# A change to a kernel

A Trainium2 kernel in raw Bass. Each change is traced through the code before it is run; then its result is given, and at the end why.

## The inputs

From the reference program:

~~~python
kernel_name = 'mk_seq_postln_d1_jaxref_r8_e93d8a'
~~~

The reference program's inputs, by name, type and shape:

~~~text
L0_attn_x: float32 [2, 2048, 128]
L0_attn_W_in: float32 [128, 512]
L0_attn_conv_w: float32 [256, 1, 4]
L0_attn_conv_b: float32 [256]
L0_attn_W_x: float32 [256, 33]
L0_attn_A_log: float32 [256, 16]
L0_attn_D_param: float32 [256]
L0_attn_dt_bias: float32 [256]
L0_attn_W_out: float32 [256, 128]
L0_ffn_w_gate: float32 [352, 128]
L0_ffn_w_up: float32 [352, 128]
L0_ffn_w_down: float32 [128, 352]
~~~

## The kernel

This version passes the check below.

~~~python
from contextlib import ExitStack
import concourse.bass as bass
from concourse import mybir
F32 = mybir.dt.float32
BF16 = mybir.dt.bfloat16
I32 = mybir.dt.int32
ALU = mybir.AluOpType
ACT = mybir.ActivationFunctionType
AX_X = mybir.AxisListType.X
P = 128
T = 512
TT = T // P
DM = 128
NH = 2
DI = NH * P
NS = 16
NTAP = 4
HALO = NTAP - 1
FI = 352
FJ = -(-FI // P)
FP = FJ * P
QB = 16
XBLK = TT * DM // QB
HBLK = TT * FI // QB
WCOLS = 2 * FP + FI
EPS = 1e-5
EXPONENT = 0x7F800000
HALF_BIT = 0x00400000
MAGIC = float(2 ** 22)
SHRINK = 1.0 + 2.0 ** -22
N_DECAY, N_DRIVE, N_H, N_CROW, N_PROD = 4, 4, 4, 4, 4
VEC_STATES = (13, 15)
PAIRED = (2, 8)
LOOK = 2
LAG = 2
WARM_UP = 18
WARM_UP_MORE = 5
HID_STEPS = (1, 2, 3, 4, 5, 6, 7, 10)
HID_PLACES = ((3, 0), (3, 1), (3, 2), (4, 0), (4, 1), (4, 2), (5, 0), (8, 0))
X1_PLACES = ((10, 2), (10, 2), (10, 2), (10, 2), (11, 0), (11, 1), (11, 2), (12, 2))
WEIGHT_PLACES = ((5, 0), (5, 1), (5, 2), (6, 0), (6, 2), (7, 0), (7, 2), (8, 0), (8, 2), (9, 2))
NORM1_PLACES = ((6, 1), (6, 2), (7, 0))
NORM2_PLACES = ((12, 2), (12, 2), (12, 2))
KEEP_LAG = 3
class Chunk:
    def __init__(self, block, side):
        self.block, self.side = block, side
        self.i = block * 2 + side
    def next(self):
        return Chunk(self.block, 1) if self.side == 0 else Chunk(self.block + 1, 0)
    def prev(self):
        return Chunk(self.block - 1, 1) if self.side == 0 else Chunk(self.block, 0)
def is_chunk(c, i):
    return isinstance(c.i, int) and c.i == i
def due(count):
    return not isinstance(count, int) or count > 0
def mamba_ffn_program(nc, x, W_in, conv_w, conv_b, W_x, A_log, D_param, dt_bias, W_out,
                      w_gate, w_up, w_down, eye, selector, out):
    n_seq, seq_len, _ = x.shape
    n_chunks = n_seq * seq_len // T
    assert n_seq == 2 and seq_len % T == 0 and n_chunks % 2 == 0
    ctx = ExitStack()
    with ctx:
        def sb(name, shape, dt=F32):
            return ctx.enter_context(nc.sbuf_tensor(name, shape, dt))
        def bank(name):
            return ctx.enter_context(nc.psum_tensor(name, [P, T], F32))
        def sem(name):
            return ctx.enter_context(nc.semaphore(name))
        ident = sb("ident", [P, P])
        sel = sb("sel", [3 * 2 * NS, 2 * NS, P], BF16)
        w_in = sb("w_in", [P, 2 * DI])
        taps_bc = sb("taps_bc", [P, DI, NTAP])
        w_conv = sb("w_conv", [P, NTAP, DI])
        conv_bias = sb("conv_bias", [P, NH])
        w_x = sb("w_x", [P, NH, 2 * NS + 1])
        w_dt = sb("w_dt", [P, NH, P])
        a_neg = sb("a_neg", [P, NH, NS])
        d_skip = sb("d_skip", [P, NH])
        dt_b = sb("dt_b", [P, NH])
        w_out = sb("w_out", [P, NH, DM])
        gate_t = sb("gate_t", [P, FP])
        up_t = sb("up_t", [P, FP])
        down_t = sb("down_t", [P, FJ, DM])
        zeros = sb("zeros", [P, T], BF16)
        minus_half = sb("minus_half", [P, TT])
        eps = sb("eps", [P, TT])
        minus_one = sb("minus_one", [P, TT])
        x_rows = sb("x_rows", [P, 2, TT, DM])
        x_t = sb("x_t", [P, 2, HALO + T])
        xc = sb("xc", [P, 2, NH, T])
        silu_z = sb("silu_z", [P, 2, NH, T])
        bc_rest = sb("bc_rest", [2 * NS, T])
        bc_mid = sb("bc_mid", [2 * NS, T], BF16)
        bc_parts = sb("bc_parts", [3 * 2 * NS, 2, T], BF16)
        dt_in = sb("dt_in", [P, NH, T])
        dt_e = sb("dt_e", [P, NH, T])
        dt = sb("dt", [P, 2, NH, T])
        u = sb("u", [P, 2, NH, T])
        decay = sb("decay", [P, N_DECAY, NH, T])
        drive = sb("drive", [P, N_DRIVE, NH, T])
        h = sb("h", [P, N_H, NH, T])
        c_row = sb("c_row", [P, N_CROW, T])
        prod = sb("prod", [P, N_PROD, NH, T])
        state = sb("state", [P, 2, NH, NS])
        y_gated = sb("y_gated", [P, NH, T])
        x_res = sb("x_res", [P, TT, DM])
        s1_rows = sb("s1_rows", [P, TT, DM])
        s2_rows = sb("s2_rows", [P, TT, DM])
        stats = sb("stats", [P, TT, 6])
        wait_carrier = sb("wait_carrier", [P, 1])
        mean_var = sb("mean_var", [P, 2, TT, 2])
        minus_mean = sb("minus_mean", [P, 2, TT])
        rstd = sb("rstd", [P, 2, TT])
        shift = sb("shift", [P, 2, TT])
        x1 = sb("x1", [P, 2, TT, DM])
        q_scale = sb("q_scale", [P, HBLK])
        q_inv = sb("q_inv", [P, HBLK])
        q_n = sb("q_n", [P, TT * FI])
        q_m = sb("q_m", [P, TT * FI])
        x1_q = sb("x1_q", [P, TT, DM])
        x1_qt = sb("x1_qt", [P, T])
        gate = sb("gate", [P, TT, FI])
        hid = sb("hid", [P, TT, FI])
        w_raw = gate[:, :, :].rearrange("p t f -> p (t f)")[:, 0:WCOLS]
        w_quant = hid[:, :, :].rearrange("p t f -> p (t f)")[:, 0:3 * FP]
        hid_q = sb("hid_q", [P, TT, FP])
        hid_qt = sb("hid_qt", [P, FJ, T])
        out_rows = sb("out_rows", [P, TT, DM])
        b_bank = [bank(f"b_bank{i}") for i in range(2)]
        c_bank = bank("c_bank")
        y_bank = [bank(f"y_bank{i}") for i in range(NH)]
        w_bank = [bank(f"w_bank{i}") for i in range(3)]
        loaded = sem("loaded")
        loaded_ffn = sem("loaded_ffn")
        zeros_ready = sem("zeros_ready")
        ws_pool = sem("ws_pool")
        ws_vec = sem("ws_vec")
        ws_act = sem("ws_act")
        ws_pe = sem("ws_pe")
        x_in = [sem(f"x_in{i}") for i in range(2)]
        x_turned = sem("x_turned")
        halo_moved = sem("halo_moved")
        xt_ready = sem("xt_ready")
        conv_done = sem("conv_done")
        xc_ready = sem("xc_ready")
        z_done = sem("z_done")
        z_ready = sem("z_ready")
        bc_done = sem("bc_done")
        bc_hi = sem("bc_hi")
        bc_r1 = sem("bc_r1")
        bc_mi = sem("bc_mi")
        bc_ready = sem("bc_ready")
        r_done = sem("r_done")
        v_ready = sem("v_ready")
        sp_abs = sem("sp_abs")
        sp_exp = sem("sp_exp")
        sp_ln = sem("sp_ln")
        dt_ready = sem("dt_ready")
        u_ready = sem("u_ready")
        b_rep = sem("b_rep")
        c_rep = sem("c_rep")
        c_ready = sem("c_ready")
        decay_ready = sem("decay_ready")
        drive_ready = sem("drive_ready")
        h_ready = sem("h_ready")
        state_kept = sem("state_kept")
        pool_prod = sem("pool_prod")
        vec_prod = sem("vec_prod")
        paired = sem("paired")
        summed = sem("summed")
        skip_ready = sem("skip_ready")
        y_out = sem("y_out")
        y_ready = sem("y_ready")
        xr_in = sem("xr_in")
        o_done = sem("o_done")
        res1 = sem("res1")
        bn1 = sem("bn1")
        mv1 = sem("mv1")
        var1 = sem("var1")
        mean1 = sem("mean1")
        rstd1 = sem("rstd1")
        shift1 = sem("shift1")
        x1_ready = sem("x1_ready")
        qx = sem("qx")
        qx_turned = sem("qx_turned")
        qxt_ready = sem("qxt_ready")
        gate_done = sem("gate_done")
        up_done = sem("up_done")
        gate_ready = sem("gate_ready")
        hid_ready = sem("hid_ready")
        qh = sem("qh")
        qh_turned = sem("qh_turned")
        qht_ready = sem("qht_ready")
        down_done = sem("down_done")
        res2 = sem("res2")
        bn2 = sem("bn2")
        mv2 = sem("mv2")
        var2 = sem("var2")
        mean2 = sem("mean2")
        rstd2 = sem("rstd2")
        shift2 = sem("shift2")
        rows_ready = sem("rows_ready")
        stored = sem("stored")
        def steps(c, s):
            return c.i * NS + (s + 1)
        def by_vector(c, s):
            return is_chunk(c, n_chunks - 1) and s in VEC_STATES
        def pool_prods(c, s):
            return c.i * NS + sum(not by_vector(c, t) for t in range(s + 1))
        def vec_prods(c, s):
            return sum(by_vector(c, t) for t in range(s + 1))
        def pairs(c, s):
            return c.i * len(PAIRED) + sum(t <= s for t in PAIRED)
        def back(c, s, n):
            s -= n
            while s < 0:
                c, s = c.prev(), s + NS
            if isinstance(c.i, int) and c.i < 0:
                return None
            return c, s
        def ahead(c, s, n):
            s += n
            while s >= NS:
                c, s = c.next(), s - NS
            return c, s
        up_bank = (w_bank[1], w_bank[2], w_bank[0], w_bank[1])
        gate_bank = (w_bank[0], w_bank[1], w_bank[2], w_bank[0])
        turn_qh_bank = (w_bank[2],) * FJ
        conv_bank = z_bank = (w_bank[0], w_bank[1])
        bc_bank, r_bank, turn_x_bank, turn_qx_bank = w_bank[0], w_bank[1], w_bank[2], w_bank[2]
        out_bank, down_bank = w_bank[2], w_bank[0]
        last_turn_qh_bank = (b_bank[0], b_bank[1], c_bank)
        last_down_bank = y_bank[1]
        def run(eng, body, tail):
            half = n_chunks // 2
            body(Chunk(-1, 1), True, False, False, False)
            body(Chunk(0, 0), True, True, False, False)
            body(Chunk(0, 1), True, True, True, False)
            body(Chunk(1, 0), True, True, True, True)
            with eng.Fori(1, half - 1, 1) as j:
                body(Chunk(j, 1), True, True, True, True)
                body(Chunk(j + 1, 0), True, True, True, True)
            body(Chunk(half - 1, 1), False, True, True, True)
            tail(Chunk(half - 1, 1), Chunk(half - 1, 0))
        n_loads, n_loads_ffn = 8, 7
        block = ctx.enter_context(nc.Block())
        @block.sync
        def _(sp):
            def load(dst, src, slow=False, to=loaded):
                sp.dma_start(dst, src, allow_slow_non_contiguous=slow).then_inc(to, 16)
            def load_rows(k):
                if due(k.i - 1):
                    sp.wait_ge(x_turned, k.i - 1)
                sp.dma_start(x_rows[:, k.side], rows_of(x, k)).then_inc(x_in[k.side], 16)
            def store(k):
                sp.wait_ge(rows_ready, k.i + 1)
                sp.dma_start(rows_of(out, k), out_rows[:, :, :]).then_inc(stored, 16)
            def rows_of(t, k):
                return t[k.side, bass.ds(k.block * T, T), :].rearrange("(t p) d -> p t d", p=P)
            load_rows(Chunk(0, 0))
            load(ident[:, :], eye)
            load(taps_bc[:, :, :], conv_w.rearrange("d o k -> o d k").broadcast_to([P, DI, NTAP]))
            load(w_in[:, :], W_in)
            load(conv_bias[:, :], conv_b.rearrange("(h p) -> p h", p=P), slow=True)
            load(w_x[:, :, :], W_x.rearrange("(h p) n -> p h n", p=P))
            load(dt_b[:, :], dt_bias.rearrange("(h p) -> p h", p=P), slow=True)
            load(a_neg[:, :, :], A_log.rearrange("(h p) n -> p h n", p=P))
            load(sel[:, :, :], selector)
            load_rows(Chunk(0, 1))
            load(d_skip[:, :], D_param.rearrange("(h p) -> p h", p=P), slow=True, to=loaded_ffn)
            load(w_out[:, :, :], W_out.rearrange("(h p) n -> p h n", p=P), to=loaded_ffn)
            load(w_raw[:, 2 * FP:WCOLS], w_down, to=loaded_ffn)
            sp.wait_ge(ws_pool, 5)
            full = FI // P * P
            for n, w in enumerate((w_gate, w_up)):
                load(w_raw[:, n * FP:n * FP + full].rearrange("p (j d) -> p j d", d=DM),
                     w[0:full, :].rearrange("(j p) d -> p j d", p=P), to=loaded_ffn)
                load(w_raw[0:FI - full, n * FP + full:(n + 1) * FP], w[full:FI, :], to=loaded_ffn)
            def body(c, A, B, C, D):
                n, m, q = c.next(), c.prev(), c.prev().prev()
                if A and due(n.i - 1):
                    load_rows(n)
                if C:
                    if due(m.i):
                        sp.wait_ge(res1, m.i)
                    sp.dma_start(x_res[:, :, :], rows_of(x, m)).then_inc(xr_in, 16)
                if D and not is_chunk(q, 0):
                    store(q.prev())
            def tail(m, q):
                sp.wait_ge(res1, m.i)
                sp.dma_start(x_res[:, :, :], rows_of(x, m)).then_inc(xr_in, 16)
                store(q.prev())
                store(q)
                store(m)
            run(sp, body, tail)
            sp.wait_ge(stored, 16 * (n_chunks + 1))
        @block.tensor
        def _(pe):
            mm, turn = nc.tensor.matmul, nc.tensor.transpose
            def warm_up(n_products):
                for _ in range(n_products):
                    mm(w_bank[0][:, :], zeros[:, 0:P], zeros[:, :], start=True, stop=True)
            pe.wait_ge(zeros_ready, 1)
            warm_up(WARM_UP)
            pe.wait_ge(loaded, 16 * n_loads)
            def turn_weights():
                pe.wait_ge(ws_vec, SETUP_Q)
                pe.wait_ge(xt_ready, 2)
                pe.wait_ge(v_ready, 2)
                pe.wait_ge(bc_r1, 2)
                for n in range(3):
                    for j in range(FJ):
                        last = turn(w_bank[n][:, j * P:(j + 1) * P],
                                    w_quant[:, (n * FJ + j) * P:(n * FJ + j + 1) * P], ident[:, :])
                    last.then_inc(ws_pe, 1)
            def turn_x(k):
                if due(k.i):
                    pe.wait_ge(xt_ready, k.i)
                if due(k.i - 2):
                    pe.wait_ge(hid_ready, (k.i - 3) * TT + 2)
                pe.wait_ge(x_in[k.side], (k.block + 1) * 16)
                for t in range(TT):
                    last = turn(turn_x_bank[:, t * P:(t + 1) * P], x_rows[:, k.side, t], ident[:, :])
                last.then_inc(x_turned, 1)
            def conv(k, half, first):
                if first == 0 and due(k.i):
                    if half == 0:
                        pe.wait_ge(bc_r1, k.i)
                    else:
                        pe.wait_ge(v_ready, k.i)
                if first == 0 and due(k.i - 2):
                    pe.wait_ge(hid_ready, (k.i - 3) * TT + 3 + half)
                pe.wait_ge(xt_ready, k.i + 1)
                if is_chunk(k, 0) and half == 0 and first == 0:
                    pe.wait_ge(ws_vec, SETUP_0)
                for tap in range(first, first + 2):
                    last = mm(conv_bank[half][:, :], w_conv[:, tap, half * P:(half + 1) * P],
                              x_t[:, k.side, tap:tap + T], start=tap == 0, stop=tap == NTAP - 1)
                if first + 2 == NTAP:
                    last.then_inc(conv_done, 1)
            def z(k, half):
                pe.wait_ge(xc_ready, k.i * NH + half + 1)
                mm(z_bank[half][:, :], w_in[:, DI + half * P:DI + (half + 1) * P], x_t[:, k.side, HALO:HALO + T],
                   start=True, stop=True).then_inc(z_done, 1)
            def bc(k):
                pe.wait_ge(xc_ready, (k.i + 1) * NH)
                pe.wait_ge(z_ready, k.i * NH + 1)
                for half in range(NH):
                    last = mm(bc_bank[0:2 * NS, :], w_x[:, half, 0:2 * NS], xc[:, k.side, half],
                              start=half == 0, stop=half == NH - 1)
                last.then_inc(bc_done, 1)
            def r(k):
                pe.wait_ge(xc_ready, (k.i + 1) * NH)
                pe.wait_ge(z_ready, (k.i + 1) * NH)
                if is_chunk(k, 0):
                    pe.wait_ge(ws_pool, 1)
                for half in range(NH):
                    last = mm(r_bank[:, :], w_dt[:, half], xc[:, k.side, half], start=half == 0, stop=half == NH - 1)
                last.then_inc(r_done, 1)
            def rows(c, s):
                if s == 0:
                    pe.wait_ge(bc_ready, c.i + 1)
                if p := back(c, s, 2):
                    pe.wait_ge(drive_ready, steps(*p))
                mm(b_bank[s % 2][:, :], sel[:, s], bc_parts[:, c.side], start=True, stop=True).then_inc(b_rep, 1)
                if p := back(c, s, 1):
                    pe.wait_ge(c_ready, steps(*p))
                mm(c_bank[:, :], sel[:, NS + s], bc_parts[:, c.side], start=True, stop=True).then_inc(c_rep, 1)
            def add(c, s):
                if s + 1 in PAIRED:
                    return
                if s == 0 and due(c.i):
                    pe.wait_ge(y_out, c.i)
                if s in PAIRED:
                    pe.wait_ge(paired, pairs(c, s))
                elif by_vector(c, s):
                    pe.wait_ge(vec_prod, vec_prods(c, s))
                else:
                    pe.wait_ge(pool_prod, pool_prods(c, s))
                for half in range(NH):
                    last = mm(y_bank[half][:, :], ident[:, :], prod[:, ring_of["prod"](c, s), half],
                              start=s == 0, stop=s == NS - 1)
                last.then_inc(summed, 2 if s in PAIRED else 1)
            def add_skip(c):
                pe.wait_ge(skip_ready, c.i + 1)
                for half in range(NH):
                    mm(y_bank[half][:, :], ident[:, :], y_gated[:, half], start=False, stop=False)
            def out_proj(m, A):
                if A:
                    pe.wait_ge(xt_ready, m.i + 3)
                elif due(m.i):
                    pe.wait_ge(hid_ready, (m.i - 1) * TT + 2)
                pe.wait_ge(y_ready, m.i + 1)
                for t in range(TT):
                    for half in range(NH):
                        last = mm(out_bank[:, t * P:(t + 1) * P], y_gated[:, half, t * P:(t + 1) * P],
                                  w_out[:, half], start=half == 0, stop=half == NH - 1)
                last.then_inc(o_done, 1)
            def turn_qx(m, B):
                if B and due(m.i):
                    pe.wait_ge(qht_ready, m.i * FJ)
                pe.wait_ge(qx, (m.i + 1) * QSTEPS)
                for t in range(TT):
                    last = turn(turn_qx_bank[:, t * P:(t + 1) * P], x1_q[:, t], ident[:, :])
                last.then_inc(qx_turned, 1)
            def gate_proj(m, t):
                mm(gate_bank[t][:, 0:FI], x1_qt[:, t * P:(t + 1) * P], gate_t[:, 0:FI],
                   start=True, stop=True).then_inc(gate_done, 1)
            def up_proj(m, t):
                mm(up_bank[t][:, 0:FI], x1_qt[:, t * P:(t + 1) * P], up_t[:, 0:FI],
                   start=True, stop=True).then_inc(up_done, 1)
            def gate_0_1_2(m, A, B):
                if not B:
                    pe.wait_ge(hid_ready, m.i * TT)
                elif due(m.i):
                    pe.wait_ge(res2, m.i)
                else:
                    pe.wait_ge(bc_r1, m.i + 3)
                if A:
                    pe.wait_ge(v_ready, m.i + 3)
                elif B:
                    pe.wait_ge(hid_ready, m.i * TT)
                pe.wait_ge(qxt_ready, m.i + 1)
                gate_proj(m, 0)
                gate_proj(m, 1)
                gate_proj(m, 2)
            def gate_3_up_0_1(q):
                pe.wait_ge(gate_ready, q.i * TT + 1)
                gate_proj(q, 3)
                pe.wait_ge(gate_ready, q.i * TT + 2)
                up_proj(q, 0)
                pe.wait_ge(gate_ready, q.i * TT + 3)
                up_proj(q, 1)
            def up_2_3(q):
                pe.wait_ge(gate_ready, q.i * TT + 4)
                up_proj(q, 2)
                pe.wait_ge(hid_ready, q.i * TT + 1)
                up_proj(q, 3)
            def turn_qh(q, j, B):
                if B:
                    if j == 0:
                        pe.wait_ge(res1, q.i + 2)
                    else:
                        pe.wait_ge(qht_ready, q.i * FJ + j)
                elif j == 0:
                    pe.wait_ge(drive_ready, n_chunks * NS)
                    pe.wait_ge(c_ready, n_chunks * NS)
                    pe.wait_ge(qht_ready, q.i * FJ)
                pe.wait_ge(qh, (q.i + 1) * QSTEPS)
                bank = (turn_qh_bank if B else last_turn_qh_bank)[j]
                for t in range(TT):
                    last = turn(bank[:, t * P:(t + 1) * P], hid_q[:, t, j * P:(j + 1) * P], ident[:, :])
                last.then_inc(qh_turned, 1)
            def down(q, A, B):
                if A:
                    pe.wait_ge(bc_r1, q.i + 4)
                if not B:
                    pe.wait_ge(y_out, n_chunks)
                    pe.wait_ge(res2, q.i)
                pe.wait_ge(qht_ready, (q.i + 1) * FJ)
                bank = down_bank if B else last_down_bank
                for t in range(TT):
                    for j in range(FJ):
                        last = mm(bank[:, t * P:(t + 1) * P], hid_qt[:, j, t * P:(t + 1) * P], down_t[:, j],
                                  start=j == 0, stop=j == FJ - 1)
                last.then_inc(down_done, 1)
            def body(c, A, B, C, D):
                n, m, q = c.next(), c.prev(), c.prev().prev()
                for s in range(NS):
                    if B:
                        if s == 0 and is_chunk(c, 0):
                            for first in range(LOOK):
                                rows(c, first)
                        if s + LOOK < NS or A:
                            rows(*ahead(c, s, LOOK))
                    if D and s == 0: gate_3_up_0_1(q)
                    if D and s == 1: up_2_3(q)
                    if s == 0 and is_chunk(c, 1): turn_weights()
                    if s == 1 and is_chunk(c, 1):
                        pe.wait_ge(ws_act, 2 + 3)
                    if A and s == 2: turn_x(n)
                    if A and not B and s == 2: warm_up(WARM_UP_MORE)
                    if A and s == 3: conv(n, 0, 0)
                    if A and s == 4: conv(n, 0, 2)
                    if C and s == 5: out_proj(m, A)
                    if A and s == 6: conv(n, 1, 0)
                    if A and s == 7: conv(n, 1, 2)
                    if A and s == 8:
                        z(n, 0)
                        z(n, 1)
                    if A and s == 9: bc(n)
                    if A and s == 10: r(n)
                    if D and s == 8: turn_qh(q, 0, B)
                    if D and s == 9: turn_qh(q, 1, B)
                    if D and s == 10: turn_qh(q, 2, B)
                    if D and s == 11: down(q, A, B)
                    if C and s == 13: turn_qx(m, B)
                    if C and s == 15: gate_0_1_2(m, A, B)
                    if B and s == 14: add_skip(c)
                    p = back(c, s, LAG)
                    if p and B:
                        add(*p)
            def tail(m, q):
                for s in range(NS - LAG, NS):
                    add(m, s)
                gate_3_up_0_1(q)
                up_2_3(q)
                out_proj(m, False)
                turn_qx(m, False)
                gate_0_1_2(m, False, False)
                gate_3_up_0_1(m)
                up_2_3(m)
                for k in (q, m):
                    for j in range(FJ):
                        turn_qh(k, j, False)
                    down(k, False, False)
            run(pe, body, tail)
        @block.scalar
        def _(act):
            fn = nc.scalar.activation
            act.wait_ge(loaded, 16 * n_loads)
            fn(a_neg[:, :, :], a_neg[:, :, :], ACT.Exp).then_inc(ws_act, 1)
            act.wait_ge(ws_act, 1)
            nc.scalar.mul(a_neg[:, :, :], a_neg[:, :, :], -1.0).then_inc(ws_act, 1)
            act.wait_ge(ws_act, 2)
            act.wait_ge(ws_vec, 3)
            def keep_weights():
                act.wait_ge(ws_pe, 3)
                nc.scalar.copy(gate_t[:, :], w_bank[0][:, 0:FP]).then_inc(ws_act, 1)
                nc.scalar.copy(up_t[:, :], w_bank[1][:, 0:FP]).then_inc(ws_act, 1)
                nc.scalar.copy(down_t[:, :, :],
                               w_bank[2][:, 0:FP].rearrange("p (j d) -> p j d", d=DM)).then_inc(ws_act, 1)
            def keep_x(k):
                if due((k.i - 1) * NH):
                    act.wait_ge(conv_done, (k.i - 1) * NH)
                if due((k.i - 1) * NH):
                    act.wait_ge(z_done, (k.i - 1) * NH)
                if due(k.i - 1):
                    act.wait_ge(xt_ready, k.i - 1)
                nc.scalar.copy(x_t[:, k.side, 0:HALO], x_t[:, k.side, T:T + HALO]).then_inc(halo_moved, 1)
                act.wait_ge(halo_moved, k.i + 1)
                act.wait_ge(x_turned, k.i + 1)
                nc.scalar.copy(x_t[:, k.side, HALO:HALO + T], turn_x_bank[:, :]).then_inc(xt_ready, 1)
            def silu_x(k, half):
                act.wait_ge(conv_done, k.i * NH + half + 1)
                if due(k.i - 1):
                    act.wait_ge(skip_ready, k.i - 1)
                    act.wait_ge(u_ready, k.i - 1)
                fn(xc[:, k.side, half], conv_bank[half][:, :], ACT.Silu,
                   bias=conv_bias[:, half:half + 1]).then_inc(xc_ready, 1)
            def silu_of_z(k, half):
                act.wait_ge(z_done, k.i * NH + half + 1)
                if due(k.i - 1):
                    act.wait_ge(y_ready, k.i - 1)
                fn(silu_z[:, k.side, half], z_bank[half][:, :], ACT.Silu).then_inc(z_ready, 1)
            def first_part(k):
                act.wait_ge(bc_done, k.i + 1)
                if not (isinstance(k.i, int) and k.i < 2):
                    if due((k.i - 1) * NS):
                        act.wait_ge(c_rep, (k.i - 1) * NS)
                    if due((k.i - 1) * NS):
                        act.wait_ge(b_rep, (k.i - 1) * NS)
                nc.scalar.copy(bc_parts[0:2 * NS, k.side], bc_bank[0:2 * NS, :]).then_inc(bc_hi, 1)
            def dt_raw(k):
                act.wait_ge(r_done, k.i + 1)
                if due(k.i):
                    act.wait_ge(dt_ready, k.i)
                for half in range(NH):
                    last = fn(dt_in[:, half], r_bank[:, :], ACT.Identity, bias=dt_b[:, half:half + 1])
                last.then_inc(v_ready, 1)
            def second_part(k):
                act.wait_ge(bc_r1, k.i + 1)
                if due(k.i):
                    act.wait_ge(bc_ready, k.i)
                nc.scalar.copy(bc_mid[:, :], bc_rest[:, :]).then_inc(bc_mi, 1)
                nc.scalar.copy(bc_parts[2 * NS:4 * NS, k.side], bc_rest[:, :]).then_inc(bc_mi, 1)
            def softplus(k):
                act.wait_ge(v_ready, k.i + 1)
                fn(dt_e[:, :, :], dt_in[:, :, :], ACT.Abs).then_inc(sp_abs, 1)
                act.wait_ge(sp_abs, k.i + 1)
                fn(dt_e[:, :, :], dt_e[:, :, :], ACT.Exp, scale=-1.0).then_inc(sp_exp, 1)
                act.wait_ge(sp_exp, k.i + 1)
                fn(dt_e[:, :, :], dt_e[:, :, :], ACT.Ln, bias=1.0).then_inc(sp_ln, 1)
            def step(c, s):
                if s == 0:
                    act.wait_ge(dt_ready, c.i + 1)
                if p := back(c, s, N_DECAY):
                    act.wait_ge(h_ready, steps(*p))
                for half in range(NH):
                    last = fn(decay[:, ring_of["decay"](c, s), half], dt[:, c.side, half], ACT.Exp,
                              scale=a_neg[:, half, s:s + 1])
                last.then_inc(decay_ready, 1)
                act.wait_ge(c_rep, steps(c, s))
                if p := back(c, s, N_CROW):
                    if by_vector(*p):
                        act.wait_ge(vec_prod, vec_prods(*p))
                    else:
                        act.wait_ge(pool_prod, pool_prods(*p))
                nc.scalar.copy(c_row[:, ring_of["c_row"](c, s)], c_bank[:, :]).then_inc(c_ready, 1)
            def keep_state(c, s):
                act.wait_ge(h_ready, steps(c, s))
                nc.scalar.copy(state[:, c.side, :, s], h[:, ring_of["h"](c, s), :, T - 1]).then_inc(state_kept, 1)
            def skip(c):
                if due(c.i):
                    act.wait_ge(o_done, c.i)
                for half in range(NH):
                    last = fn(y_gated[:, half], xc[:, c.side, half], ACT.Identity, scale=d_skip[:, half:half + 1])
                last.then_inc(skip_ready, 1)
            def y_from_psum(m):
                act.wait_ge(summed, (m.i + 1) * NS)
                for half in range(NH):
                    last = nc.scalar.copy(y_gated[:, half], y_bank[half][:, :])
                last.then_inc(y_out, 1)
            def silu_gate(m, t):
                act.wait_ge(gate_done, m.i * TT + t + 1)
                if due(m.i * TT):
                    act.wait_ge(hid_ready, m.i * TT)
                fn(gate[:, t], gate_bank[t][:, 0:FI], ACT.Silu).then_inc(gate_ready, 1)
            def keep_qx(m):
                act.wait_ge(qx_turned, m.i + 1)
                if due(m.i * TT):
                    act.wait_ge(up_done, m.i * TT)
                nc.scalar.copy(x1_qt[:, :], turn_qx_bank[:, :]).then_inc(qxt_ready, 1)
            def norm(k, which, rows, dst, shift_sem, free, free_count, done):
                act.wait_ge(shift_sem, k.i + 1)
                if due(free_count):
                    act.wait_ge(free, free_count)
                for t in range(TT):
                    last = fn(dst[:, t], rows[:, t], ACT.Identity, scale=rstd[:, which, t:t + 1],
                              bias=shift[:, which, t:t + 1])
                last.then_inc(done, 1)
            def norm1(k):
                norm(k, 0, s1_rows, x1[:, k.side], shift1, res2, k.i - 1, x1_ready)
            def norm2(k):
                norm(k, 1, s2_rows, out_rows, shift2, stored, (k.i + 1) * 16, rows_ready)
            def keep_qh(q, j, B):
                act.wait_ge(qh_turned, q.i * FJ + j + 1)
                if due(q.i):
                    act.wait_ge(down_done, q.i)
                nc.scalar.copy(hid_qt[:, j], (turn_qh_bank if B else last_turn_qh_bank)[j][:, :]).then_inc(qht_ready, 1)
            def exp_tables():
                nc.scalar.preload_act_table_set("natural_log_exp_and_others")
            exp_tables()
            def body(c, A, B, C, D):
                n, m, q = c.next(), c.prev(), c.prev().prev()
                for s in range(NS):
                    if B:
                        step(c, s)
                        if p := back(c, s, KEEP_LAG):
                            keep_state(*p)
                    if D and s == 1:
                        for t in range(TT):
                            silu_gate(q, t)
                        exp_tables()
                    if D and not is_chunk(q, 0) and s == 2: norm2(q.prev())
                    if C and s == 4: y_from_psum(m)
                    if B and s == 13: skip(c)
                    if s == 2 and is_chunk(c, 1): keep_weights()
                    if A and s == 4: keep_x(n)
                    if A and s == 9:
                        silu_x(n, 0)
                        silu_x(n, 1)
                        silu_of_z(n, 0)
                        silu_of_z(n, 1)
                        exp_tables()
                    if C and s == 10: norm1(m)
                    if D and s == 10: keep_qh(q, 0, B)
                    if A and s == 11:
                        first_part(n)
                    if D and s == 12: keep_qh(q, 2, B)
                    if A and s == 12:
                        dt_raw(n)
                        if not B:
                            second_part(n)
                        softplus(n)
                    if D and s == 11: keep_qh(q, 1, B)
                    if A and B and s == 13: second_part(n)
                    if C and s == 15: keep_qx(m)
            def tail(m, q):
                for t in range(TT):
                    silu_gate(q, t)
                norm2(q.prev())
                y_from_psum(m)
                norm1(m)
                keep_qx(m)
                for t in range(TT):
                    silu_gate(m, t)
                for k in (q, m):
                    for j in range(FJ):
                        keep_qh(k, j, False)
                    norm2(k)
            run(act, body, tail)
        @block.vector
        def _(vec):
            V = nc.vector
            def quantise(step, q, base, src, blocks, dst, spread_n, buffers=(q_n, q_m, q_scale, q_inv)):
                width = blocks * QB
                n_, m_ = buffers[0][:, 0:width], buffers[1][:, 0:width]
                scale, inv = buffers[2][:, 0:blocks], buffers[3][:, 0:blocks]
                by_block = lambda t: t.rearrange("p (b k) -> p b k", k=QB)
                if step > 1:
                    vec.wait_ge(q, base + step - 1)
                if step == 1:
                    V.tensor_reduce(scale, by_block(src), AX_X, ALU.max, apply_absolute_value=True).then_inc(q, 1)
                if step == 2:
                    V.tensor_scalar(scale, scale, 1.0 / 6.0, 1e-12, ALU.mult, ALU.max).then_inc(q, 1)
                if step == 3:
                    V.tensor_scalar(inv, scale, SHRINK, None, ALU.mult).then_inc(q, 1)
                if step == 4:
                    V.reciprocal(inv, inv).then_inc(q, 1)
                if step == 5:
                    V.tensor_tensor(by_block(n_), by_block(src), inv.unsqueeze(2).broadcast_to([P, blocks, QB]),
                                    ALU.mult).then_inc(q, 1)
                if step == 6:
                    V.tensor_scalar(m_.bitcast(I32), n_.bitcast(I32), EXPONENT, HALF_BIT,
                                    ALU.bitwise_and, ALU.bitwise_or).then_inc(q, 1)
                if step == 7:
                    V.tensor_scalar(m_, m_, 1.5, MAGIC, ALU.max, ALU.mult).then_inc(q, 1)
                if step == 8:
                    V.tensor_tensor(n_, n_, m_, ALU.add).then_inc(q, 1)
                if step == 9:
                    V.tensor_tensor(n_, n_, m_, ALU.subtract).then_inc(q, 1)
                if step == 10:
                    V.tensor_tensor(dst, spread_n(n_), shape_scale(scale, blocks, spread_n), ALU.mult).then_inc(q, 1)
            def shape_scale(t, blocks, shape):
                return t[:, 0:blocks].unsqueeze(2).broadcast_to([P, blocks, QB]) if shape is by_blocks else \
                    t[:, 0:blocks].rearrange("p (t b) -> p t b", t=TT).unsqueeze(3).broadcast_to(
                        [P, TT, blocks // TT, QB])
            def by_blocks(t):
                return t.rearrange("p (b k) -> p b k", k=QB)
            def by_tiles(t):
                return t.rearrange("p (t b k) -> p t b k", t=TT, k=QB)
            V.memset(state[:, :, :, :], 0.0).then_inc(ws_vec, 1)
            V.memset(x_t[:, :, T:T + HALO], 0.0).then_inc(ws_vec, 1)
            V.memset(hid_q[:, :, :], 0.0).then_inc(ws_vec, 1)
            vec.wait_ge(loaded, 16 * n_loads)
            for tap in range(NTAP):
                last = V.tensor_tensor(w_conv[:, tap], w_in[:, 0:DI], taps_bc[:, :, tap], ALU.mult)
            last.then_inc(ws_vec, 1)
            assert SETUP_0 == 4
            def quantise_weights(step):
                if step == 1:
                    vec.wait_ge(loaded_ffn, 16 * n_loads_ffn)
                if step == 10:
                    vec.wait_ge(ws_pool, 6)
                quantise(step, ws_vec, SETUP_0, w_raw[:, :], WCOLS // QB, by_blocks(w_quant[:, 0:WCOLS]), by_blocks)
            def quantise_x1(step, m, D, last=False):
                if step == 1:
                    if last:
                        vec.wait_ge(summed, n_chunks * NS)
                    elif D:
                        vec.wait_ge(qh, m.i * QSTEPS)
                    else:
                        vec.wait_ge(ws_vec, SETUP_Q)
                    vec.wait_ge(x1_ready, m.i + 1)
                if step == 10 and due(m.i):
                    vec.wait_ge(qx_turned, m.i)
                quantise(step, qx, m.i * QSTEPS, x1[:, m.side].rearrange("p t d -> p (t d)"), XBLK,
                         by_blocks(x1_q[:, :, :].rearrange("p t d -> p (t d)")), by_blocks,
                         tuple(prod[:, b % N_PROD, b // N_PROD] for b in range(4)) if last else
                         (q_n, q_m, q_scale, q_inv))
            def quantise_hid(step, q, last=False):
                if step == 1 and last:
                    vec.wait_ge(qh, q.i * QSTEPS)
                if step == 1:
                    vec.wait_ge(qx, (q.i + 1) * QSTEPS)
                    vec.wait_ge(hid_ready, (q.i + 1) * TT)
                if step == 10 and due(q.i):
                    vec.wait_ge(qh_turned, q.i * FJ)
                quantise(step, qh, q.i * QSTEPS, hid[:, :, :].rearrange("p t f -> p (t f)"), HBLK,
                         hid_q[:, :, 0:FI].rearrange("p t (b k) -> p t b k", k=QB), by_tiles)
            def drive_step(c, s):
                if s == 0:
                    vec.wait_ge(u_ready, c.i + 1)
                vec.wait_ge(b_rep, steps(c, s))
                if p := back(c, s, N_DRIVE):
                    vec.wait_ge(h_ready, steps(*p))
                row = b_bank[s % 2][:, :].unsqueeze(1).broadcast_to([P, NH, T])
                V.tensor_tensor(drive[:, ring_of["drive"](c, s)], u[:, c.side], row, ALU.mult).then_inc(drive_ready, 1)
            def scan_step(c, s, half):
                if half == 0:
                    vec.wait_ge(decay_ready, steps(c, s))
                    vec.wait_ge(drive_ready, steps(c, s))
                if half == 0 and (p := back(c, s, N_H)):
                    if by_vector(*p):
                        vec.wait_ge(vec_prod, vec_prods(*p))
                    else:
                        vec.wait_ge(pool_prod, pool_prods(*p))
                    vec.wait_ge(state_kept, steps(*p))
                last = V.tensor_tensor_scan(h[:, ring_of["h"](c, s), half], decay[:, ring_of["decay"](c, s), half],
                                            drive[:, ring_of["drive"](c, s), half],
                                            state[:, c.side, half, s:s + 1], ALU.mult, ALU.add)
                if half == NH - 1:
                    last.then_inc(h_ready, 1)
            def weigh(c, s):
                vec.wait_ge(c_ready, steps(c, s))
                vec.wait_ge(h_ready, steps(c, s))
                if p := back(c, s, N_PROD):
                    vec.wait_ge(summed, steps(*p))
                row = c_row[:, ring_of["c_row"](c, s)].unsqueeze(1).broadcast_to([P, NH, T])
                V.tensor_tensor(prod[:, ring_of["prod"](c, s)], h[:, ring_of["h"](c, s)], row,
                                ALU.mult).then_inc(vec_prod, 1)
            def bc_rest1(k):
                vec.wait_ge(bc_done, k.i + 1)
                vec.wait_ge(bc_hi, k.i + 1)
                if due(k.i * 2):
                    vec.wait_ge(bc_mi, k.i * 2)
                V.tensor_tensor(bc_rest[:, :], bc_bank[0:2 * NS, :], bc_parts[0:2 * NS, k.side],
                                ALU.subtract).then_inc(bc_r1, 1)
            def third_part(k):
                vec.wait_ge(bc_mi, (k.i + 1) * 2)
                V.tensor_tensor(bc_parts[4 * NS:6 * NS, k.side], bc_rest[:, :], bc_mid[:, :],
                                ALU.subtract).then_inc(bc_ready, 1)
            def softplus(k):
                vec.wait_ge(sp_ln, k.i + 1)
                if due(k.i - 1):
                    vec.wait_ge(decay_ready, (k.i - 1) * NS)
                V.scalar_tensor_tensor(dt[:, k.side], dt_in[:, :, :], 0.0, dt_e[:, :, :], ALU.max,
                                       ALU.add).then_inc(dt_ready, 1)
            def dt_times_x(k):
                vec.wait_ge(dt_ready, k.i + 1)
                vec.wait_ge(xc_ready, (k.i + 1) * NH)
                V.tensor_tensor(u[:, k.side], dt[:, k.side], xc[:, k.side], ALU.mult).then_inc(u_ready, 1)
            def gate_y(m):
                vec.wait_ge(y_out, m.i + 1)
                vec.wait_ge(z_ready, (m.i + 1) * NH)
                V.tensor_tensor(y_gated[:, :, :], y_gated[:, :, :], silu_z[:, m.side], ALU.mult).then_inc(y_ready, 1)
            def add_rows(k, bank, done, other, rows, rows_read, res):
                vec.wait_ge(done, k.i + 1)
                if due(k.i):
                    vec.wait_ge(rows_read, k.i)
                V.tensor_tensor(rows[:, :, :], bank[:, :].rearrange("p (t d) -> p t d", d=DM),
                                other, ALU.add).then_inc(res, 1)
            def row_stats(k, rows, res, bn):
                vec.wait_ge(res, k.i + 1)
                for t in range(TT):
                    V.bn_stats(stats[:, t], rows[:, t]).then_inc(bn, 1)
            def mean_and_variance(k, which, bn, mv):
                vec.wait_ge(bn, (k.i + 1) * TT)
                V.memset(wait_carrier[:, :], 0.0)
                for t in range(TT):
                    V.bn_aggr(mean_var[:, which, t], stats[:, t]).then_inc(mv, 1)
            def norm1_stats(m, part):
                if part == 0:
                    vec.wait_ge(xr_in, (m.i + 1) * 16)
                    add_rows(m, out_bank, o_done, x_res[:, :, :], s1_rows, x1_ready, res1)
                if part == 1: row_stats(m, s1_rows, res1, bn1)
                if part == 2: mean_and_variance(m, 0, bn1, mv1)
            def norm2_stats(q, part, B):
                if part == 0:
                    add_rows(q, down_bank if B else last_down_bank, down_done, x1[:, q.side], s2_rows, rows_ready, res2)
                if part == 1: row_stats(q, s2_rows, res2, bn2)
                if part == 2: mean_and_variance(q, 1, bn2, mv2)
            def hidden(m, t):
                vec.wait_ge(up_done, m.i * TT + t + 1)
                vec.wait_ge(gate_ready, m.i * TT + t + 1)
                V.tensor_tensor(hid[:, t], gate[:, t], up_bank[t][:, 0:FI], ALU.mult).then_inc(hid_ready, 1)
            def between(c, A, C, D, s, place):
                n, m, q = c.next(), c.prev(), c.prev().prev()
                at = (s, place)
                if D:
                    if at == (1, 2):
                        hidden(q, 0)
                        hidden(q, 1)
                    if at == (2, 2):
                        hidden(q, 2)
                        hidden(q, 3)
                    for step, where in enumerate(HID_PLACES):
                        if at == where: quantise_hid(HID_STEPS[step], q)
                if is_chunk(c, 0):
                    for step, where in enumerate(WEIGHT_PLACES):
                        if at == where: quantise_weights(step + 1)
                if C:
                    for part, where in enumerate(NORM1_PLACES):
                        if at == where: norm1_stats(m, part)
                    for step, where in enumerate(X1_PLACES):
                        if at == where: quantise_x1(HID_STEPS[step], m, D)
                if A:
                    if at == (11, 1): bc_rest1(n)
                    if at == (12, 1): softplus(n)
                    if at == (13, 1): third_part(n)
                if D:
                    for part, where in enumerate(NORM2_PLACES):
                        if at == where: norm2_stats(q, part, True)
            def body(c, A, B, C, D):
                if not B:
                    bc_rest1(c.next())
                    third_part(c.next())
                    softplus(c.next())
                    dt_times_x(c.next())
                    return
                if is_chunk(c, 0):
                    drive_step(c, 0)
                for s in range(NS):
                    if s + 1 < NS or A:
                        drive_step(*ahead(c, s, 1))
                    between(c, A, C, D, s, 0)
                    scan_step(c, s, 0)
                    between(c, A, C, D, s, 1)
                    scan_step(c, s, 1)
                    if by_vector(c, s):
                        weigh(c, s)
                    between(c, A, C, D, s, 2)
            def tail(m, q):
                gate_y(m)
                for t in range(TT):
                    hidden(q, t)
                quantise_hid(1, q)
                for part in range(3):
                    norm1_stats(m, part)
                for step in range(2, 8):
                    quantise_hid(step, q)
                for step in range(1, QSTEPS + 1):
                    quantise_x1(step, m, True, last=True)
                quantise_hid(10, q)
                for t in range(TT):
                    hidden(m, t)
                for step in range(1, 6):
                    quantise_hid(step, m, last=True)
                for part in range(3):
                    norm2_stats(q, part, False)
                for step in range(6, QSTEPS + 1):
                    quantise_hid(step, m)
                for part in range(3):
                    norm2_stats(m, part, False)
            run(vec, body, tail)
        @block.gpsimd
        def _(pool):
            G = nc.gpsimd
            G.memset(zeros[:, :], 0.0).then_inc(zeros_ready, 1)
            pool.wait_ge(loaded, 16 * n_loads)
            for half in range(NH):
                last = G.tensor_copy(w_dt[:, half], w_x[:, half, 2 * NS:2 * NS + 1].broadcast_to([P, P]))
            last.then_inc(ws_pool, 1)
            G.memset(minus_half[:, :], -0.5).then_inc(ws_pool, 1)
            G.memset(minus_one[:, :], -1.0).then_inc(ws_pool, 1)
            G.memset(out_rows[:, :, :], 0.0).then_inc(stored, 16)
            G.memset(eps[:, :], EPS).then_inc(ws_pool, 1)
            G.memset(w_raw[:, 0:2 * FP], 0.0).then_inc(ws_pool, 1)
            G.memset(w_quant[:, WCOLS:], 0.0).then_inc(ws_pool, 1)
            def weigh(c, s):
                pool.wait_ge(c_ready, steps(c, s))
                pool.wait_ge(h_ready, steps(c, s))
                if p := back(c, s, N_PROD):
                    pool.wait_ge(summed, steps(*p))
                row = c_row[:, ring_of["c_row"](c, s)].unsqueeze(1).broadcast_to([P, NH, T])
                G.tensor_tensor(prod[:, ring_of["prod"](c, s)], h[:, ring_of["h"](c, s)], row,
                                ALU.mult).then_inc(pool_prod, 1)
            def pair(c, s):
                pool.wait_ge(pool_prod, pool_prods(c, s))
                total = prod[:, ring_of["prod"](c, s)]
                G.tensor_tensor(total, total, prod[:, ring_of["prod"](c, s - 1)], ALU.add).then_inc(paired, 1)
            def inverse_deviation(k, which, mv, var, mean, rstd_sem, shift_sem, normed):
                if due(k.i):
                    pool.wait_ge(normed, k.i)
                pool.wait_ge(mv, (k.i + 1) * TT)
                G.tensor_tensor(rstd[:, which], mean_var[:, which, :, 1], eps[:, :], ALU.add).then_inc(var, 1)
                G.tensor_tensor(minus_mean[:, which], mean_var[:, which, :, 0], minus_one[:, :],
                                ALU.mult).then_inc(mean, 1)
                pool.wait_ge(var, k.i + 1)
                G.tensor_tensor(rstd[:, which], rstd[:, which], minus_half[:, :], ALU.pow).then_inc(rstd_sem, 1)
                pool.wait_ge(rstd_sem, k.i + 1)
                pool.wait_ge(mean, k.i + 1)
                G.tensor_tensor(shift[:, which], minus_mean[:, which], rstd[:, which], ALU.mult).then_inc(shift_sem, 1)
            def round_up(q, base, blocks):
                n_, m_ = q_n[:, 0:blocks * QB], q_m[:, 0:blocks * QB]
                pool.wait_ge(q, base + 7)
                G.tensor_tensor(n_, n_, m_, ALU.add).then_inc(q, 1)
            def round_down(q, base, blocks):
                n_, m_ = q_n[:, 0:blocks * QB], q_m[:, 0:blocks * QB]
                pool.wait_ge(q, base + 8)
                G.tensor_tensor(n_, n_, m_, ALU.subtract).then_inc(q, 1)
            pool.wait_ge(ws_pool, 6)
            def dt_times_x(k):
                pool.wait_ge(dt_ready, k.i + 1)
                pool.wait_ge(xc_ready, (k.i + 1) * NH)
                if due(k.i - 1):
                    pool.wait_ge(drive_ready, (k.i - 1) * NS)
                G.tensor_tensor(u[:, k.side], dt[:, k.side], xc[:, k.side], ALU.mult).then_inc(u_ready, 1)
            def gate_y(m):
                pool.wait_ge(y_out, m.i + 1)
                pool.wait_ge(z_ready, (m.i + 1) * NH)
                G.tensor_tensor(y_gated[:, :, :], y_gated[:, :, :], silu_z[:, m.side], ALU.mult).then_inc(y_ready, 1)
            def body(c, A, B, C, D):
                n, m, q = c.next(), c.prev(), c.prev().prev()
                for s in range(NS):
                    if B and not by_vector(c, s):
                        weigh(c, s)
                    if B and s in PAIRED:
                        pair(c, s)
                    if C and s == 2: gate_y(m)
                    if B and D and s == 4: round_up(qh, q.i * QSTEPS, HBLK)
                    if B and D and s == 5: round_down(qh, q.i * QSTEPS, HBLK)
                    if C and s == 6: inverse_deviation(m, 0, mv1, var1, mean1, rstd1, shift1, x1_ready)
                    if B and C and s == 10:
                        round_up(qx, m.i * QSTEPS, XBLK)
                        round_down(qx, m.i * QSTEPS, XBLK)
                    if D and s == 12: inverse_deviation(q, 1, mv2, var2, mean2, rstd2, shift2, rows_ready)
                    if A and B and s == 12: dt_times_x(n)
            def tail(m, q):
                inverse_deviation(m, 0, mv1, var1, mean1, rstd1, shift1, x1_ready)
                round_up(qh, q.i * QSTEPS, HBLK)
                round_down(qh, q.i * QSTEPS, HBLK)
                inverse_deviation(q, 1, mv2, var2, mean2, rstd2, shift2, rows_ready)
                inverse_deviation(m, 1, mv2, var2, mean2, rstd2, shift2, rows_ready)
            run(pool, body, tail)
QSTEPS = 10
SETUP_0 = 4
SETUP_Q = SETUP_0 + QSTEPS
RINGS = {"decay": N_DECAY, "drive": N_DRIVE, "h": N_H, "c_row": N_CROW, "prod": N_PROD}
ring_of = {name: (lambda c, s, n=n: s % n) for name, n in RINGS.items()}
_INS = ["L0_attn_x", "L0_attn_W_in", "L0_attn_conv_w", "L0_attn_conv_b", "L0_attn_W_x", "L0_attn_A_log",
        "L0_attn_D_param", "L0_attn_dt_bias", "L0_attn_W_out", "L0_ffn_w_gate", "L0_ffn_w_up", "L0_ffn_w_down"]
def kernel(**inputs):
    import ml_dtypes
    import numpy as np
    from concourse import bacc
    from concourse.bass_utils import run_bass_kernel_spmd
    nc = bacc.Bacc("TRN2", target_bir_lowering=False, num_devices=1)
    arrays, args = {}, []
    def give(name, a):
        arrays[name] = np.ascontiguousarray(a)
        args.append(nc.dram_tensor(name, a.shape, mybir.dt.from_np(a.dtype), kind="ExternalInput").ap())
    for name in _INS:
        give(f"in_{name}", np.asarray(inputs[name]))
    rows = 2 * NS
    give("eye", np.eye(P, dtype=np.float32))
    pick = np.tile(np.eye(rows, dtype=np.float32), (3, 1))
    give("selector", np.repeat(pick[:, :, None], P, axis=2).astype(ml_dtypes.bfloat16))
    shape = inputs["L0_attn_x"].shape
    out = nc.dram_tensor("out", shape, F32, kind="ExternalOutput").ap()
    mamba_ffn_program(nc, *args, out)
    r = run_bass_kernel_spmd(nc, [arrays], core_ids=[0])
    return r.results[0]["out"]
~~~

## The check

Each version is built for the chip and then run in the instruction-level simulator with its race detector on. The run must end, and the outputs must be finite and agree with the reference within bounds. A version can fail by a data race, a semaphore race, a deadlock, NaN or inf, wrong values, a read of memory that it has not written, or a refusal by the build. The simulator fills memory that was never written with NaN and refuses most reads of bytes that still belong to an earlier tile.

## Change 1, to the kernel above

~~~diff
--- before.py
+++ after.py
@@ -243,7 +243,7 @@
                 body(Chunk(j + 1, 0), True, True, True, True)
             body(Chunk(half - 1, 1), False, True, True, True)
             tail(Chunk(half - 1, 1), Chunk(half - 1, 0))
-        n_loads, n_loads_ffn = 8, 7
+        n_loads, n_loads_ffn = 9, 6
         block = ctx.enter_context(nc.Block())
         @block.sync
         def _(sp):
@@ -264,11 +264,11 @@
             load(w_in[:, :], W_in)
             load(conv_bias[:, :], conv_b.rearrange("(h p) -> p h", p=P), slow=True)
             load(w_x[:, :, :], W_x.rearrange("(h p) n -> p h n", p=P))
+            load(d_skip[:, :], D_param.rearrange("(h p) -> p h", p=P), slow=True)
             load(dt_b[:, :], dt_bias.rearrange("(h p) -> p h", p=P), slow=True)
             load(a_neg[:, :, :], A_log.rearrange("(h p) n -> p h n", p=P))
             load(sel[:, :, :], selector)
             load_rows(Chunk(0, 1))
-            load(d_skip[:, :], D_param.rearrange("(h p) -> p h", p=P), slow=True, to=loaded_ffn)
             load(w_out[:, :, :], W_out.rearrange("(h p) n -> p h n", p=P), to=loaded_ffn)
             load(w_raw[:, 2 * FP:WCOLS], w_down, to=loaded_ffn)
             sp.wait_ge(ws_pool, 5)
@@ -654,8 +654,8 @@
                             silu_gate(q, t)
                         exp_tables()
                     if D and not is_chunk(q, 0) and s == 2: norm2(q.prev())
-                    if C and s == 4: y_from_psum(m)
-                    if B and s == 13: skip(c)
+                    if C and s == 3: y_from_psum(m)
+                    if B and s == 7: skip(c)
                     if s == 2 and is_chunk(c, 1): keep_weights()
                     if A and s == 4: keep_x(n)
                     if A and s == 9:
~~~

### Trace

1. The diff, in order.
- `n_loads, n_loads_ffn = 9, 6`: the thresholds on `loaded` and `loaded_ffn`.
- The `d_skip` load moves ahead of `dt_b` and now increments `loaded`.
- Scalar body: `y_from_psum(m)` moves from s==4 to s==3 (reads `y_bank`, writes `y_gated`, increments `y_out`).
- Scalar body: `skip(c)` moves from s==13 to s==7 (reads `xc`, `d_skip`; writes `y_gated`; increments `skip_ready`).

2. Load counts. On `loaded`: ident, taps_bc, w_in, conv_bias, w_x, d_skip, dt_b, a_neg, sel = 9, total 144. All waits use `16 * n_loads` = 144, the full total. The Trainium skill's DMA page says an intermediate count does not tell which bytes landed; only the full total is used. On `loaded_ffn`: w_out, w_down, then two weights times two loads = 6, total 96, and `quantise_weights(1)` waits 96. Both counts match.

3. Is `d_skip` present at the earlier read? `act.wait_ge(loaded, 16 * n_loads)` heads the Scalar program, so skip(0) at s==7 reads landed bytes. The former ordering came indirectly through the Vector wait at (5,0); it is no longer needed.

4. Does `y_from_psum` at s==3 overwrite skip data still being read? `add_skip(m)` is issued at s==14 of body m, before `add(m,14)` and `add(m,15)`, and matmuls complete in program order on TensorE. `act.wait_ge(summed, (m.i + 1) * NS)` needs add(m,15). For m=0 the pair counts give 16: 14 units from singles and pairs through s=13, then 2 more. The write and the bank read are therefore behind add_skip and every sum.

5. Can the next chunk write `y_bank` during that copy? `add(c,0)` waits `y_out >= c.i`, incremented by the last copy. Closed.

6. Can Scalar s==3 deadlock? It needs PE through s==1. PE there issues rows(c,3), needing drive(c,1) and c_ready(c,2), both from Scalar s<=2 and Vector s<=1. `up_2_3(q)` needs silu_gate(q,*) at Scalar s==1 and hidden(q,0) at Vector (1,2). scan(c,1) needs state_kept(m,13), given at Scalar s==0. Pool's product (m,15) belongs to the previous body. No dependency reaches past Scalar s==3.

7. Chunk 1: PE at s==1 waits `ws_act` 5, met by `keep_weights()` at Scalar s==2. step(1,2) before it needs c_rep(1,2), issued at PE s==0. It still lies before the moved s==3 call. Closed.

8. Does skip(c) at s==7 clobber `y_gated` of m? The chain is y_out -> Pool `gate_y(m)` -> y_ready -> PE `out_proj` -> o_done. `act.wait_ge(o_done, c.i)` with c.i = m.i+1 requires the out_proj of m complete. For c=0 there is no earlier user. For c=1 the value is 1; for the last chunk it is n_chunks-1, supplied by that body's PE s==5, not the tail.

9. Can waiting for o_done at Scalar s==7 deadlock? Before out_proj at PE s==5 come:
- rows(c,7), needing c_ready(c,6) (Scalar s==6) and drive(c,5) (Vector s==4).
- turn_x(n), needing hid_ready from Vector (1,2).
- conv(n,0,*), needing xt_ready from `keep_x(n)` at Scalar s==4.
- add(c,2), needing Pool pair(c,2), issued before gate_y.

out_proj itself needs `xt_ready` m.i+3 = c.i+2 (Scalar s==4) and y_ready, from Pool s==2 after y_out at Scalar s==3. With A false it needs hid_ready (m.i-1)*4+2, from Vector by (2,2). Nothing comes from Scalar after s==7.

10. Could Pool be held before helping Scalar reach s==7? Its s==4 `round_up` waits for qh step 7 at Vector (5,0). Before that Vector needs b_rep(c,6), issued by PE s==4. Scalar step(c,7) needs only pool_prod(c,3), before that wait. Scans up to s==4 need pool_prod(c,0) and state_kept(c,0), the latter at Scalar s==3 before y_from_psum. No cycle.

11. Is the skip value preserved until add_skip(c) at PE s==14? Writers of `y_gated` between are gate_y(m), already finished by step 8, and y_from_psum(c), later. `silu_x(n)` at s==9 writes the other side of `xc`; the one that reuses this side waits skip_ready c.i+1. The `xc` values read were fenced to Scalar by bc_done in the previous body, since `bc` waits xc_ready and `first_part` waits bc_done.

12. Activation table: skip uses Identity, at s==7 with the exp set loaded. norm2 at s==2 uses Identity after `exp_tables()` likewise, and the Trainium skill's ScalarE page lists identity as filler in every set. Chunk 0 has the set from body(-1). Values unchanged.

13. Tail: y_from_psum(m) overwrites skip(m) after summed reaches n_chunks*16, which follows add_skip(m). The tail code is unaffected.

14. No fault is found. The riskiest new access is skip(c) writing `y_gated` six steps earlier, closed by `act.wait_ge(o_done, c.i)`; the new `d_skip` timing is closed by the 144 wait. The forecast is a pass.

Verdict before the run: it passes the check (chance of passing: 95 in 100).

### Result

The version passed the check.

## Why change 1 passed

A near version failed with a data race:

~~~text
RaceCondition: Single-core race (core 0)
READ(d_skip) without proper synchronization with prior op WRITE(d_skip) that updates loaded_ffn to 16, but this READ only waited on loaded_ffn >= 0. The prior op is SDMA packets on HWDGE queue of SP (qSPDynamicHW) engines 0,1,2,3,4,5,6,7,8,9,10,11,12,13,14,15 (#10 on engine 0).
Prior Instruction I-62 :  SP DMACopy out=[dt.float32@d_skip_set:[[2, 128], [1, 2], [1, 1]]] in=[dt.float32@in_L0_attn_D_param_set:[[1, 128], [128, 2], [1, 1]]] queue=qSPDynamicHW mode=Copy oob_is_err=True cce_op=AluOpType.bypass single_packet=False ant_dge_precooked=True  update:S[loaded_ffn]+=16
[cut]
~~~

From that version to this one:

~~~diff
--- before.py
+++ after.py
@@ -244,5 +244,5 @@
             body(Chunk(half - 1, 1), False, True, True, True)
             tail(Chunk(half - 1, 1), Chunk(half - 1, 0))
-        n_loads, n_loads_ffn = 8, 7
+        n_loads, n_loads_ffn = 9, 6
         block = ctx.enter_context(nc.Block())
         @block.sync
@@ -265,9 +265,9 @@
             load(conv_bias[:, :], conv_b.rearrange("(h p) -> p h", p=P), slow=True)
             load(w_x[:, :, :], W_x.rearrange("(h p) n -> p h n", p=P))
+            load(d_skip[:, :], D_param.rearrange("(h p) -> p h", p=P), slow=True)
             load(dt_b[:, :], dt_bias.rearrange("(h p) -> p h", p=P), slow=True)
             load(a_neg[:, :, :], A_log.rearrange("(h p) n -> p h n", p=P))
             load(sel[:, :, :], selector)
             load_rows(Chunk(0, 1))
-            load(d_skip[:, :], D_param.rearrange("(h p) -> p h", p=P), slow=True, to=loaded_ffn)
             load(w_out[:, :, :], W_out.rearrange("(h p) n -> p h n", p=P), to=loaded_ffn)
             load(w_raw[:, 2 * FP:WCOLS], w_down, to=loaded_ffn)
~~~

The easiest place to break was `skip(c)` in chunk 0, which now reads `d_skip` at s==7. This version issues that load without `to=loaded_ffn`, so it counts on `loaded`. Nine loads make 144, and Scalar opens with `act.wait_ge(loaded, 16 * n_loads)`. The rule, from the DMA skill page, is that only the full count proves the data landed.

The near version kept `d_skip` first on `loaded_ffn`. Its message names that write, "updates loaded_ffn to 16", and a read that "only waited on loaded_ffn >= 0". The reading instruction is cut off; it is likely `skip` of chunk 0. Only Vector waits on `loaded_ffn`, in `quantise_weights(1)` at place (5, 0). By s==7 Scalar has waited for `h_ready` 5 through `keep_state`, and scan 4 precedes that place.

In the passing kernel, skip ran at s==13, after `keep_state` had waited for `h_ready` 11. Scan 10 follows (5, 0), so `d_skip` was covered indirectly.

The early write to `y_gated` stays safe through `act.wait_ge(o_done, c.i)`.

On a chip. No chip run of this version is shown, and a pass in the simulator leaves that open.

The trace in hindsight. The forecast was right. Steps 2 and 3 decided it: nine loads, 144, and the wait at the head of Scalar. Step 3 also named the old protection, the Vector wait at (5,0), whose loss is the near version's race.

Step 10 is false in "Scalar step(c,7) needs only pool_prod(c,3)". It also waits for `h_ready` of (c,3) and `c_rep` of (c,7), and the `keep_state` beside it waits for `h_ready` of (c,4). Those come from Vector s==3 and s==4 and from PE s==5, so no cycle follows.

The pass settles, in the simulator, the deadlock doubts of steps 6, 9 and 10 and the `y_gated` doubts of steps 4, 8 and 11.

To carry over. When a read of a loaded constant moves earlier on an engine that never waits on that load's semaphore itself, find which other engine's wait covered it and whether that wait still precedes the new place. If the load moves to another semaphore, recount both totals.
